# A change to a kernel

A Trainium2 kernel in raw Bass. Each change is traced through the code before it is run; then its result is given, and at the end why.

## The inputs

The reference program's inputs, by name, type and shape:

~~~text
x: float32 [4, 512, 288]
cond_1152: float32 [4, 288]
L0_cond_P: float32 [288, 64]
L0_cond_W: float32 [2016, 288]
L0_cond_b: float32 [2016]
L1_cond_W_qkv: float32 [288, 864]
L1_cond_b_qkv: float32 [864]
L1_cond_W_proj: float32 [288, 288]
L1_cond_b_proj: float32 [288]
L1_cond_W_fc1: float32 [288, 1152]
L1_cond_b_fc1: float32 [1152]
L1_cond_W_fc2: float32 [1152, 288]
L1_cond_b_fc2: float32 [288]
L1_cond_W_ada: float32 [288, 1728]
L1_cond_b_ada: float32 [1728]
L2_cond_w_qkv: float32 [288, 864]
L2_cond_b_qkv: float32 [864]
L2_cond_w_proj: float32 [288, 288]
L2_cond_b_proj: float32 [288]
L2_cond_qn_g: float32 [18]
L2_cond_qn_b: float32 [18]
L2_cond_kn_g: float32 [18]
L2_cond_kn_b: float32 [18]
L2_cond_w1: float32 [288, 1152]
L2_cond_b1: float32 [1152]
L2_cond_w2: float32 [1152, 288]
L2_cond_b2: float32 [288]
L2_cond_w_ada: float32 [288, 1728]
L2_cond_b_ada: float32 [1728]
L3_cond_w_adaln: float32 [288, 1728]
L3_cond_b_adaln: float32 [1728]
L3_cond_w_qkv: float32 [288, 864]
L3_cond_b_qkv: float32 [864]
L3_cond_w_proj: float32 [288, 288]
L3_cond_b_proj: float32 [288]
L3_cond_w_gate: float32 [288, 4]
L3_cond_w1: float32 [4, 288, 1152]
L3_cond_b1: float32 [4, 1152]
L3_cond_w2: float32 [4, 1152, 288]
L3_cond_b2: float32 [4, 288]
~~~

## The kernel

This version passes the check below. Parts that the changes do not touch are left out, as marked.

~~~python
from contextlib import ExitStack
import math
import numpy as np
import concourse.bass as bass
from concourse import mybir
F32 = mybir.dt.float32
F32R = mybir.dt.float32r
U32 = mybir.dt.uint32
ALU = mybir.AluOpType
ACT = mybir.ActivationFunctionType
AX = mybir.AxisListType.X
B, N, C = 4, 512, 288
H, HD = 16, 18
FF = 4 * C
D = 64
LAYERS = 3
EXPERTS = (1, 1, 4)
TT = N // 128
FT = FF // 128
QT = 5
QROWS = (126, 126, 126, 126, 72)
SCALE = float(HD) ** -0.5
LN_EPS, QK_EPS = 1e-6, 1e-5
VW = HD + 1
PASSES = ((0, 0), (1, 1), (0, 2), (1, 3), (2, 0), (3, 1), (4, 4))
KROWS = (128, 128, 128, 128, 96)
BROW = 96
QROWK = (128, 128, 128, 128, BROW + 2)
QR1, QR2, QROW, HALF = HD, 2 * HD, 3 * HD, 64
STEPS = 4 * B
SQUARINGS, DEGREE = 14, 6
ROUNDS = DEGREE - 1 + SQUARINGS
EARLY = 2
LAST, SEL = LAYERS - 1, B - 1
TG = 3
TN = 128 * TG
GROUPED = (2 * SEL * N + EXPERTS[-1] * (TN - 1)) // TN
FRONT = EXPERTS[-1]
WINDOWS = (B, B, GROUPED + EXPERTS[-1])
WBASE = [sum(WINDOWS[:l]) for l in range(LAYERS + 1)]
REGION = SEL * N
XROWS = (EXPERTS[-1] + 1) * REGION
CW = C + 64
PAY = CW + 8
FAR = 65536.0
PLACED = 16 * 8
CONSTS = 35
LEAD = 3
SKP = 2048
AW = C + C // 2
PTICKS = 31
def ticks():
    seq = [("p", 0, i, 0) for i in range(PTICKS)]
    starts_a, starts_m = [], []
    for l in range(LAYERS):
        starts_a.append(len(seq))
        seq += [("a", l, s, u) for s in range(STEPS) for u in range(8)]
        starts_m.append(len(seq))
        tiles = WINDOWS[l] * FT
        seq += [("m", l, n, half) for n in range(tiles + 2) for half in range(2)]
    return seq, starts_a, starts_m
TICKS, AT, MT = ticks()
PIECES = [("wq", 0, 0, c) for c in range(3)]
for _l in range(LAYERS):
    PIECES += [("w1", _l, 0, c) for c in range(3)] + [("w2", _l, 0, c) for c in range(3)]
    if _l + 1 < LAYERS:
        PIECES += [("wq", _l + 1, 0, c) for c in range(3)]
for _v in range(1, WINDOWS[-1]):
    PIECES += [("w1", LAST, _v, c) for c in range(3)] + [("w2", LAST, _v, c) for c in range(3)]
PIECE = {key: n for n, key in enumerate(PIECES)}
PIECE_DMAS = {("wq", 2): 4, ("w1", 2): 3}
THREE = PIECE["w1", LAST, 2, 0]
def raw_slot(n):
    return n % 2 if n < THREE else (n - THREE) % 3
def raw_total(n):
    return 16 * sum(PIECE_DMAS.get((PIECES[i][0], PIECES[i][3]), 1) for i in range(n + 1) if raw_slot(i) == raw_slot(n))
def slot_before(n):
    return max([i + 1 for i in range(n) if raw_slot(i) == raw_slot(n)], default=0)
def attention_window(l, b):
    y, z, y2 = b + 1, b - 1, b + 2
    out = [(0, "agate", l, b, 0)]
    for g in range(4):
        s = 4 * b + g
        if s + 1 < STEPS:
            out.append((8 * g, "max", l, s + 1, 0))
        if s > 0:
            out += [(8 * g + 1, "out", l, s - 1, 0), (8 * g + (3 if g == 0 else 7), "turn", l, s - 1, 0)]
    if z >= 0:
        turns = (10, 12, 18, 20) if l == 1 else (6, 10, 14, 18)
        out += [(t, "proj", l, z, k) for k, t in enumerate(turns)]
    if y < B:
        if l != 1:
            out += [(t, "place", l, y, g) for g, t in enumerate((8, 16, 24, 32))]
            out += [(t, "qk", l, y, j) for j, t in enumerate((2, 4, 12, 20, 22))]
            out += [(t, "v", l, y, k) for k, t in enumerate((1, 9, 17, 25))]
        else:
            out += [(t, "place", l, y, g) for g, t in enumerate((9, 16, 24, 32))]
            for k, t in enumerate((1, 2, 3, 5)):
                out += [(t, "tok", l, y, TT + k), (t + 2, "var", l, y, TT + k)]
            out += [(7, "root", l, y, 1), (9, "inverse", l, y, 1)]
            out += [(t, "qk", l, y, j) for j, t in enumerate((6, 7, 14, 17, 27))]
            out += [(t, "v", l, y, k) for k, t in enumerate((4, 11, 15, 22))]
    if y2 < B:
        out += [(4 + t, "stats1", l, y2, t) for t in range(TT)]
        out += [(12 if l == 1 else 18, "mean1", l, y2, 0)]
        out += [(t, "ln1", l, y2, c) for c, t in enumerate((23, 25, 26) if l == 1 else (26, 27, 29))]
        if l == 1:
            for k, t in enumerate((28, 29, 30, 31)):
                out += [(t, "tok", l, y2, k), (t + 2, "var", l, y2, k)]
            out += [(33, "root", l, y2, 0), (35, "inverse", l, y2, 0)]
    if b == 0:
        out += [(2, "wp", l, 0, 0)] if l > 0 else []
    if b == 1:
        out += [(2, "mlpc", l, 0, 0)]
    if (l, b) == (LAST, 1):
        out += [(6, "setup", l, 0, 0)]
    if b == B - 1:
        out += [(2 + t, "stats2", l, 0, t) for t in range(TT)] + [(12, "mean2", l, 0, 0)]
        out += [(t, "ln2", l, 0, c) for c, t in enumerate((21, 23, 25))]
        first = PIECE["w1", l, 0, 0]
        out += [(t, "load", l, first + q, 0) for q, t in enumerate((0, 0, 5, 9, 13, 17))]
        out += [(4 + 4 * q, "split", l, first + q, 0) for q in range(6)]
        if l + 1 < LAYERS:
            out += [(t, "load", l, PIECE["wq", l + 1, 0, 0] + q, 0) for q, t in enumerate((21, 26))]
        else:
            out += [(10, "wg", l, 0, 0)]
    return out
def leaving(l):
    out = [(2, "out", l, STEPS - 1, 0), (4, "turn", l, STEPS - 1, 0)]
    out += [(6 + 2 * t, "proj", l, B - 1, t) for t in range(TT)] + [(15, "b2", l, 0, 0)]
    out += [(t // 2, "stats2", l, 1, t) for t in range(TT)] + [(2, "mean2", l, 1, 0)]
    return out + [(t, "ln2", l, 1, c) for c, t in enumerate((9, 11, 13))]
def dense_window(l, v):
    n = l + 1
    out = [(4, "fin", l, v - 1, 0)] if v > 0 else []
    if v == 0:
        out += leaving(l)
        out += [(8, "load", l, PIECE["wq", n, 0, 2], 0)]
        for c in range(3):
            out += [(4 + 5 * c, "centre", n, c, 0)] if n == 1 else []
            out += [(5 + 5 * c, "split", n, PIECE["wq", n, 0, c], 0)]
        out += [(17, "bias", n, 0, 0)]
    if v == 1:
        out += [(0, "ones", n, 0, 0)]
        out += [(t // 2, "stats2", l, 2, t) for t in range(TT)] + [(2, "mean2", l, 2, 0)]
        out += [(t, "ln2", l, 2, c) for c, t in enumerate((7, 9, 11))]
        out += [(10 + t // 2, "stats1", n, 0, t) for t in range(TT)] + [(12, "mean1", n, 0, 0)]
        out += [(t, "ln1", n, 0, c) for c, t in enumerate((17, 19, 21))]
    if v == 2:
        out += [(0, "vones", n, 0, 0)]
        out += [(t // 2, "stats2", l, 3, t) for t in range(TT)] + [(3, "mean2", l, 3, 0)]
        if n != 1:
            out += [(t, "ln2", l, 3, c) for c, t in enumerate((8, 10, 12))]
            out += [(t, "qk", n, 0, j) for j, t in enumerate((5, 7, 9, 13, 15))]
            out += [(t, "place", n, 0, g) for g, t in enumerate((9, 11))]
            out += [(16, "v", n, 0, 0), (17, "v", n, 0, 1)]
            out += [(14 + w, "warm", n, w, 0) for w in range(4)]
        else:
            out += [(t, "ln2", l, 3, c) for c, t in enumerate((10, 12, 14))]
            for k, t in enumerate((5, 6, 7, 8, 9, 11, 13, 15)):
                out += [(t, "tok", n, 0, k), (t + 2, "var", n, 0, k)]
            out += [(10, "root", n, 0, 0), (12, "inverse", n, 0, 0), (17, "root", n, 0, 1), (19, "inverse", n, 0, 1)]
            out += [(15, "qk", n, 0, 0), (16, "qk", n, 0, 1)]
            out += [(t, "place", n, 0, g) for g, t in enumerate((18, 25))]
    if v == 3:
        if n != 1:
            out += [(0, "v", n, 0, 2), (1, "v", n, 0, 3)]
            out += [(w - 4, "warm", n, w, 0) for w in range(4, 16)]
            out += [(6, "max", n, 0, 0)]
            out += [(5 + t // 2, "stats1", n, 1, t) for t in range(TT)] + [(7, "mean1", n, 1, 0)]
            out += [(t, "ln1", n, 1, c) for c, t in enumerate((12, 14, 16))]
        else:
            out += [(t, "v", n, 0, t) for t in range(TT)]
            out += [(t, "qk", n, 0, j) for j, t in ((2, 5), (3, 7), (4, 8))]
            out += [(4 + w, "warm", n, w, 0) for w in range(16)]
            out += [(14, "max", n, 0, 0)]
            out += [(3 + t // 2, "stats1", n, 1, t) for t in range(TT)] + [(5, "mean1", n, 1, 0)]
            out += [(t, "ln1", n, 1, c) for c, t in enumerate((10, 11, 12))]
            for k, t in enumerate((15, 16, 17, 18)):
                out += [(t, "tok", n, 1, k), (t + 2, "var", n, 1, k)]
            out += [(20, "root", n, 1, 0), (22, "inverse", n, 1, 0)]
        out += [(21, "fin", l, 3, 0)]
        out += [(18, "place", n, 0, 2), (18, "place", n, 0, 3)]
    return out
def acc(U):
    return TT * min(U, WBASE[LAST] + FRONT) + TG * max(U - WBASE[LAST] - FRONT, 0)
def tile_of(v):
    return v - FRONT if FRONT <= v < FRONT + GROUPED else None
def expert_of(v):
    return v
def grouped_window(l, v):
    out = [(4, "fin", l, v - 1, 0)] if v > 0 else []
    i = v - FRONT
    if v > 0 and tile_of(v - 1) is not None:
        out += [(4, "yadd", l, i - 1, 0)]
    if v == 0:
        out += leaving(l)
        for b, gate, turn, power, place, weight, move in ((0, 14, 15, 16, None, 18, None), (1, 17, 19, 21, 22, 23, 30),
                                                          (2, 30, 32, 35, 35, 41, 42), (3, 43, 45, 47, 48, 50, 51)):
            out += [(gate, "gate", l, b, 0), (turn, "gturn", l, b, 0), (power, "gexp", l, b, 0), (weight, "weigh", l, b, 0)]
            if b > 0:
                out += [(place, "rank", l, b, 0), (move, "scatter", l, b, 0)]
        out += [(4, "modrow", l, 1, 0), (12, "mod", l, 1, 0), (18, "modrow", l, 2, 0), (29, "mod", l, 2, 0),
                (31, "modrow", l, 3, 0), (38, "mod", l, 3, 0), (50, "table", l, 0, 0)]
        out += [(16 + t // 2, "stats2", l, 2, t) for t in range(TT)] + [(18, "mean2", l, 2, 0)]
        out += [(24 + 2 * c, "ln2", l, 2, c) for c in range(3)]
        out += [(26 + t // 2, "stats2", l, 3, t) for t in range(TT)] + [(28, "mean2", l, 3, 0)]
        out += [(36 + 2 * c, "ln2", l, 3, c) for c in range(3)]
        out += [(17, "init", l, b, 0) for b in range(1, B)]
    if v + 1 < WINDOWS[l]:
        first = PIECE["w1", l, v + 1, 0]
        loads = {0: (-2, -2, 4, 6, 9, 11), 1: (0, 1, 2, 8, 10, 12), 2: (-3, -2, -1, 8, 10, 11)}.get(v, (-3, -2, -1, 8, 10, 12))
        out += [(t, "load", l, first + q, 0) for q, t in enumerate(loads)]
        out += [(t, "split", l, first + q, 0) for q, t in enumerate((5, 7, 9, 12, 14, 16) if v > 0 else (1, 3, 7, 9, 12, 15))]
        out += [(9 if v > 0 else 16, "side", l, v + 1, 0)]
    if i == -1:
        out += [(4, "xg", l, 0, 0), (14, "ext", l, 0, 0)] + [(11 + 2 * c, "lng", l, 0, c) for c in range(3)]
    if i == 0:
        out += [(6, "init", l, 0, 0)]
    if 0 <= i < GROUPED - 1:
        out += [(1, "xg", l, i + 1, 0), (14, "ext", l, i + 1, 0)] + [(11 + 2 * c, "lng", l, i + 1, c) for c in range(3)]
    if i >= 0:
        out += [(6 + 2 * t, "gsum", l, i, t) for t in range(TG)]
    if v == WINDOWS[l] - 1:
        out += [(21, "fin", l, v, 0), (21, "yadd", l, i, 0)]
    return out
def opening():
    out = [(0, "ones", 0, 0, 0), (0, "vones", 0, 0, 0)]
    out += [(2 + g, "onerow", 0, 0, g) for g in range(4)]
    out += [(0, "ym", 0, 0, 0), (1, "l0", 0, 0, 0), (1, "add", 0, 0, 0)]
    out += [(1, "stats1", 0, 0, t) for t in range(TT)] + [(1, "mean1", 0, 0, 0), (2, "add", 0, 1, 0)]
    out += [(t, "ln1", 0, 0, c) for c, t in enumerate((5, 6, 7))]
    out += [(t, "qk", 0, 0, j) for j, t in enumerate((8, 9, 13, 14, 18))]
    out += [(t, "v", 0, 0, k) for k, t in enumerate((10, 11, 16, 21))]
    out += [(12, "ym", 0, 1, 0), (12, "l0", 0, 1, 0), (12, "add", 0, 2, 0), (12, "add", 0, 3, 0)]
    out += [(13, "stats1", 0, 1, t) for t in range(TT)] + [(14, "mean1", 0, 1, 0)]
    out += [(t, "place", 0, 0, g) for g, t in enumerate((11, 17, 20, 24))]
    out += [(t, "warm", 0, w, 0) for w, t in enumerate((15, 15, 16, 17, 18, 19, 20, 21, 23, 24, 25, 26, 27, 28, 29, 30))]
    out += [(t, "ln1", 0, 1, c) for c, t in enumerate((24, 26, 28))]
    return out + [(22, "max", 0, 0, 0)]
def items():
    out = [(t, *key) for t, *key in opening()]
    for l in range(LAYERS):
        for b in range(B):
            out += [(AT[l] + 32 * b + t, *key) for t, *key in attention_window(l, b)]
        for v in range(WINDOWS[l]):
            rows = dense_window(l, v) if l < LAST else grouped_window(l, v)
            out += [(MT[l] + 2 * FT * v + t, *key) for t, *key in rows]
    for t, kind, l, b, k in [x for x in out if x[1] in ("mean1", "mean2")]:
        out += [(t + 3 + (i if TICKS[t][0] == "a" else 0), "scale", l, b, TT * (kind == "mean2") + i) for i in range(TT)]
    return sorted(out, key=lambda x: x[0])
ITEMS = items()
ON_BANK = ("ln1", "ln2", "lng", "qk", "tok", "v", "max", "proj", "gate", "gturn", "rank")
def number(kinds):
    return {tuple(key): n for n, key in enumerate(key for t, *key in ITEMS if key[0] in kinds)}
MISC = number(ON_BANK)
HELD = number(("ln1", "ln2", "lng", "qk"))
HELD_KEYS = list(HELD)
NORM = number(("mean1", "mean2"))
NORM_KEYS = list(NORM)
QKS = number(("qk",))
QK_KEYS = list(QKS)
TOK = number(("tok",))
ROOT = number(("root",))
def row_bank(l, s, i):
    if s >= 2:
        return 3 + (16 * (s - 2) + i) % 3
    if l == 0 and s == 0:
        return (5, 6, 0, 1, 2)[i % 5]
    return 5 + i % 2
def hidden_bank(l, s):
    ahead = l == LAST
    return 5 if s == 1 or ahead and s % 2 == 1 else 4
def piece_window(l, v):
    return v if l == LAST else 0
def row_room(l, s, i):
    k = 16 * s + i
    before = [m for m in range(k) if row_bank(l, m // 16, m % 16) == row_bank(l, s, i)]
    return before[-1] + 1 if before else 0
LAG = {
    "PE": dict(ym=0, l0=0, ln1=0, ln2=0, qk=0, tok=0, v=0, max=0, proj=0, gate=0, gturn=0, rank=0, lng=0, warm=0),
    "ACT": dict(ym=0, scale=0, root=1, ln1=0, ln2=0, lng=0, gate=0, qk=0, tok=0, max=0, split=0, bias=0, wg=0),
    "DVE": dict(add=0, inverse=0, stats1=0, stats2=0, mean1=0, mean2=0, v=0, proj=0, out=0, turn=0, warm=0, var=0, root=0, centre=0, fin=0,
                gturn=0, weigh=0, rank=0, table=0, mod=0, split=1, ext=0, gsum=0),
    "POOL": dict(gexp=0, setup=0, scatter=0, yadd=0, mean1=1, mean2=1, ln1=1, ln2=1, lng=1, qk=1, out=1, proj=1, tok=1, root=2, split=1, centre=1, fin=1, wg=1,
                 ones=0, vones=0),
    "SP": dict(onerow=0, qk=2, max=1, place=0, load=0, wp=0, agate=0, mlpc=0, b2=0,
               modrow=0, xg=0, side=0, init=0),
}
def in_parts(t, kind, l):
    return TICKS[t][0] == "a" and (kind == "proj" or kind == "qk" and l != 1)
def agenda(engine):
    out = [[] for _ in TICKS]
    for t, *key in ITEMS:
        if key[0] not in LAG[engine]:
            continue
        at, parts = t + LAG[engine][key[0]], in_parts(t, key[0], key[1])
        if engine == "PE":
            out[at].append((*key, (0, 1) if not parts else (0,)))
            if parts:
                out[at + 1].append((*key, (1,)))
        else:
            out[min(at + parts, len(TICKS) - 1)].append(tuple(key))
    return out
def query_unit(i):
    return i // 8, 1 - i % 2, i % 8 // 2
def key_unit(u):
    return u % 4 // 2, u % 2, u // 4
def build(nc, a, out):
    with ExitStack() as ctx:
        start = nc.sbuf_base + (-nc.sbuf_base) % 32
        def at(offset, name, shape, dt=F32):
            return nc.alloc_sbuf_tensor_at(name, shape, dt, offset=start + offset)
        ps = ctx.enter_context(nc.psum_tensor("ps", [128, 8, 512], F32))
        sk_rows = nc.dram_tensor("sk_rows", (B, SKP), F32)
        gate_rows = nc.dram_tensor("gate_rows", (LAYERS, B, 2, C), F32).ap()
        heads_t = nc.dram_tensor("heads_t", (B, 2 * H, 2, HD, N), F32).ap()
        mod_rows = nc.dram_tensor("mod_rows", (B, 2, CW), F32).ap()
        tok_rows = nc.dram_tensor("tok_rows", (XROWS, PAY), F32).ap()
# ... lines 320 to 324 left out
        QK = at(o_qk, "QK", [128, 4, 2, 2, N], F32R)
        stage = at(o_stage, "stage", [126, 2, 2, N], F32R)
        WQ = at(o_wq, "WQ", [128, 5, 3 * C], F32R)
        V = at(o_v, "V", [128, 2, TT, 320])
        HQ = at(o_hq, "HQ", [128, 5, N], F32R)
# ... lines 330 to 333 left out
        G = at(o_pr, "G", [128, 3, 2, N], F32R)
        GL = at(o_qk, "GL", [128, FT - 3, 2, N], F32R)
        g32 = at(o_pr + 12288, "g32", [128, 2, N])
        raw = at(o_raw, "raw", [128, 2, FF])
        QN = at(o_raw, "QN", [128, TT, 2 * C])
        WP = at(o_wp, "WP", [128, 4, C])
# ... lines 340 to 342 left out
        XG = [at(o_qk + 43776 + 5760 * z, f"XG{z}", [128, TT, PAY]) for z in range(2)]
        modr = at(o_qk + 43776 + 11520, "modr", [128, 2, CW])
        def hq(b):
            return HQ if b else HQ0
        def hm(l, b):
            return ((HQ, HMv, HQ, HMq) if l < LAST else (HQ, HMv, HQ0, HMv))[b]
        def window_x(l, v):
            if l < LAST:
                return hm(l, v), ("ln2", l, v, 2)
            i = tile_of(v)
            return (hm(l, 0), ("ln2", l, 0, 2)) if i is None else (tile_x(i), ("lng", l, i, 2))
        def tile_x(i):
            return (HQ0, HMv)[i % 2]
        mrow = W1[0][96:112, 4, 0:256].rearrange("p (z n) -> p z n", z=2)
        here = [o_rest]
        def rest(name, shape, dt=F32):
            n = 4
            for x in shape[1:]:
                n *= x
            here[0] += n + (-n) % 32
            return at(here[0] - n - (-n) % 32, name, shape, dt)
        X = rest("X", [128, B * TT, C])
# ... lines 365 to 419 left out
        before = rest("before", [128, 4])
# ... lines 421 to 429 left out
        def early(where, name, shape):
            n = 4
            for x in shape[1:]:
                n *= x
            spot = spots[where]
            spot[0] += n + (-n) % 32
            assert spot[0] <= spot[1], name
            return at(spot[0] - n - (-n) % 32, name, shape)
        WA = [at(o, f"WA{l}", [128, 3, 6 * C]) for l, o in enumerate((o_qk, o_w1, o_w2))]
        YT = early("late", "YT", [128, 2, N])
        YM = early("late", "YM", [128, 2, N])
        PT = early("late", "PT", [128, C])
        Mid = early("late", "Mid", [128, 2, D])
        Wsk = early("high", "Wsk", [128, 3, SKP])
        XT = [early("high", "XT", [128, 2, 3, N]), at(o_v, "XT1", [128, 2, 3, N])]
        EX = early("high", "EX", [128, 2, 2, 2, D])
        EM = early("high", "EM", [128, 2, 2, 2, D])
        skrow = early("high", "skrow", [128, N])
        arow = early("high", "arow", [128, 2, AW])
        BB = early("low", "BB", [128, 2, 2, D])
# ... lines 450 to 453 left out
        GT = early("low", "GT", [128, 2 * D])
# ... lines 455 to 463 left out
        RG = early("low", "RG", [128, 4, D + LEAD])
        G2 = early("low", "G2", [128, 4, 2 * D])
        W = early("low", "W", [128, 2 * D])
        SH = early("low", "SH", [128, D + LEAD])
        roots = early("low", "roots", [128, D + LEAD, 2])
        rootd = early("low", "rootd", [128, D])
        NB = early("low", "NB", [128, D])
        small = early("low", "small", [128, 8])
        halves = early("low", "halves", [128, 2])
        RT = early("low", "RT", [128, D])
        Up = early("low", "Up", [128, 2, D])
        X1 = early("low", "X1", [128, 2, D])
        def half(b):
            return slice(D * (b % 2), D * (b % 2) + D)
        def sem(name):
            return ctx.enter_context(nc.semaphore(name))
# ... lines 480 to 593 left out
        def step():
            steps[0] += 1
            return steps[0]
        pool_steps = [0]
        def pool_step():
            pool_steps[0] += 1
            return pool_steps[0]
        def phase_end(eng):
            eng.sem_inc(phase_over, 1)
        def parts(dst, c):
            if c < 2:
                return dst[:, c, :], dst[:, 2 + c, :], slice(0, 128)
            return dst[0:96, 4, :], dst[32:64, 4, :], slice(32, 64)
        def bc3(ap, n):
            return ap.unsqueeze(1).broadcast_to([ap.shape[0], n, ap.shape[1]])
        def target(kind, l, i):
            return hq(i) if kind == "ln1" else hm(l, i) if kind == "ln2" else tile_x(i)
        def hq_over(l, b):
            ends = [("v", l, b, TT - 1), ("tok", l, b, 2 * TT - 1) if l == 1 else ("qk", l, b, QT - 1)]
            return max(MISC[k] for k in ends) + 1
        def proj_over(l, b):
            return MISC["proj", l, b, TT - 1] + 1
        def turn_bank(z, t):
            return (1, 2, 3, 4)[t] if z == 0 else (5, 0, 6, 5)[t]
        def mlp_in_total(l):
            return 16 * ((1 + B) * (l + 1) + (4 if l == LAST else 0))
        def b2_total(l):
            return 16 * (l + 1)
        def b2_at(l, v):
            return b2row[:, 0, :] if l < LAST else agate[:, v % 2, :]
        def side_total(v):
            return 32 * ((v + 1) // 2)
        ALL_XS = 16 * 2 * TT * SEL
        FINAL = FT * (WBASE[LAYERS] - 1)
        ROUNDED = FT * WBASE[LAST]
        def wide_of(n):
            return N if n < FT * (WBASE[LAST] + FRONT) else TN
        def g_at(n):
            return GL[:, n - FINAL - 3] if n >= FINAL + 3 else G[:, n % 3]
        def raw_at(n):
            return raw[:, raw_slot(n), :] if raw_slot(n) < 2 else WP[:, :, :].rearrange("p g c -> p (g c)")
        def weights(n):
            kind, l, e, c = PIECES[n]
            src = raw_at(n)
            if kind == "w2":
                dst = W2[e % 2]
                return (dst[:, 0, 3 * c:3 * c + 3, :], dst[:, 1, 3 * c:3 * c + 3, :], slice(0, 128), slice(0, 128),
                        src[:, 0:3 * C].rearrange("p (t c) -> p t c", c=C))
            dst, cols, last = (WQ, 3 * C, BROW + 2) if kind == "wq" else (W1[e % 2], FF, 96)
            if c < 2:
                return dst[:, c, :], dst[:, 2 + c, :], slice(0, 128), slice(0, 128), src[:, 0:cols]
            return dst[0:last, 4, :], dst[64:last, 4, :], slice(0, last), slice(64, last), src[:, 0:cols]
        block = ctx.enter_context(nc.Block())
        @block.sync
        def _(sp):
# ... lines 649 to 654 left out
            def turned(b):
                p, z = divmod(b, 2)
                sp.dma_start(XT[p][:, z, 0:2, :], a["xT"][b, 0:256, :].rearrange("(c p) n -> p c n", p=128)).then_inc(xt_in[p], 16)
                sp.dma_start(XT[p][0:32, z, 2, :], a["xT"][b, 256:C, :]).then_inc(xt_in[p], 16)
# ... lines 659 to 664 left out
            def wide(src):
                return src.broadcast_to([128, C])
            experts = {v: expert_of(v) for v in range(WINDOWS[-1]) if tile_of(v) is None}
            experts[FRONT] = 0
            def expert(v):
                if v not in experts:
                    sp.wait_ge(table_ready, 1)
                    i = tile_of(v)
                    experts[v] = sp.value_load(tab[0:1, 0, i - 1:i], min_val=0, max_val=EXPERTS[-1] - 1)
                return experts[v]
# ... lines 675 to 731 left out
            def spill(l, b, j):
                key = ("qk", l, b, j)
                sp.wait_ge(low_done, HELD[key] + 1)
                z, n = QKS[key] % 2, QROWS[j] // HD
                for part in range(2):
                    sp.dma_start(heads_t[b, 7 * j:7 * j + n, part],
                                 stage[0:QROWS[j], z, part, :].bitcast(F32)).then_inc(heads_out[j], 16)
            def place(l, b, g):
                for j in range(8 * g // 7, (8 * g + 7) // 7 + 1):
                    sp.wait_ge(heads_out[j], 32 * (B * l + b + 1))
# ... lines 742 to 757 left out
            def one_rows(g):
                sp.wait_ge(ones_set, 1)
                for half in range(2):
                    row = HALF * half + QROW
                    sp.dma_start(QK[row:row + 1, g, 1, :, :].bitcast(F32),
                                 HQ[BROW:BROW + 1, 4, :].bitcast(F32).unsqueeze(1).broadcast_to([1, 2, N])).then_inc(qk_in[g], 16)
            def place_max(l, s):
                m = STEPS * l + s
                sp.wait_ge(misc_free, MISC["max", l, s, 0] + 1)
                for i in range(4):
                    row = HALF * (i // 2) + QROW
                    sp.dma_start(QK[row:row + 1, s % 4, 0, i % 2, :].bitcast(F32).rearrange("o (t n) -> o t n", t=TT),
                                 mrow[TT * i:TT * i + TT, m % 2, :].bitcast(F32)).then_inc(mrow_in[m % 2], 16)
# ... lines 771 to 797 left out
            def mod_load(b):
                sp.wait_ge(mod_out, 96)
                if b == 1:
                    sp.wait_ge(misc_full, hq_over(LAST, B - 1))
                else:
                    sp.wait_ge(mod_done, b - 1)
                for r in range(2):
                    sp.dma_start(modr[:, r, :], mod_rows[b, r:r + 1, :].broadcast_to([128, CW])).then_inc(modr_in, 16)
            def tile_load(l, v):
                sp.wait_ge(xs_out, ALL_XS)
                if v >= 2:
                    sp.wait_ge(misc_full, MISC["lng", l, v - 2, 2] + 1)
                    sp.wait_ge(ext_ready, v - 1)
                row = 0
                if v > 0:
                    sp.wait_ge(table_ready, 1)
                    row = sp.value_load(tab[0:1, 1, v - 1:v], min_val=0, max_val=XROWS - TN)
                sp.dma_start(XG[v % 2][:, 0:TG, :], tok_rows[bass.ds(row, TN), :].rearrange("(t p) c -> p t c", p=128)).then_inc(xg_in[v % 2], 16)
            def first_rows(b):
                if b > 0:
                    sp.wait_ge(proj_done, STEPS * LAST + TT * (b + 1))
                    done = init_out
                else:
                    sp.wait_ge(out_ready, TT)
                    done = out_done
                sp.dma_start(out[b].rearrange("(t p) c -> p t c", p=128), X[:, TT * b:TT * b + TT, :]).then_inc(done, 16)
            def side_load(l, v):
                sp.wait_ge(misc_free, proj_over(l, B - 1))
                if v >= 4:
                    sp.wait_ge(f_free, FT * (WBASE[l] + v - 3))
                if v >= 2:
                    sp.wait_ge(acc_free, acc(WBASE[l] + v - 1))
                x = expert(v)
                sp.dma_start(b1col[:, v % 4, :], a[f"b1_{l}"][bass.ds(x * 128, 128), :]).then_inc(side_in[v % 2], 16)
                sp.dma_start(b2_at(l, v), wide(a[f"b2_{l}"][bass.ds(x, 1)])).then_inc(side_in[v % 2], 16)
            for todo in agenda("SP"):
                for kind, l, i, k in todo:
                    if kind == "qk":
                        spill(l, i, k)
                    elif kind == "place":
                        place(l, i, k)
                    elif kind == "max":
                        place_max(l, i)
# ... lines 841 to 858 left out
        def _(pool):
# ... lines 860 to 917 left out
            def root_pair(t):
                pool.wait_ge(g_copied, t + 1)
                p = t + LEAD
                pool.tensor_tensor(roots[D:128, p, :], RG[D:128, t % 4, p:p + 1].broadcast_to([D, 2]), halves[D:128, :],
                                   ALU.pow).then_inc(root_ready, 1)
                pool.wait_ge(root_ready, t + 1)
            def low_weights(n):
                hi, lo, rows, low, src = weights(n)
                pool.wait_ge(raw_hi, n + 1)
                high = hi if low.start == 0 else hi[64:low.stop]
                pool.tensor_tensor(lo, src[low], high.bitcast(F32), ALU.subtract).then_inc(raw_lo, 1)
                pool.wait_ge(raw_lo, n + 1)
# ... lines 930 to 935 left out
            def norm(key):
                i = NORM[key]
                pool.wait_ge(var_ready, TT * (i + 1))
                pool.tensor_scalar(var4[:, :], mv[:, :, 1], LN_EPS, None, ALU.add).then_inc(pool_done, 1)
                pool.wait_ge(pool_done, pool_step())
                pool.tensor_tensor(rstd[:, :], var4[:, :], neghalf[:, 0:TT], ALU.pow).then_inc(pool_done, 1)
                pool.wait_ge(pool_done, pool_step())
                pool.tensor_tensor(shift[:, :], mv[:, :, 0], rstd[:, :], ALU.mult).then_inc(pool_done, 1)
                pool.wait_ge(pool_done, pool_step())
                pool.tensor_scalar(shift[:, :], shift[:, :], -1.0, None, ALU.mult).then_inc(rstd_ready, 1)
                pool.wait_ge(rstd_ready, i + 1)
            def per_head(x):
                return x.unsqueeze(2).broadcast_to([x.shape[0], x.shape[1], HD])
            def work(kind, l, i, k):
# ... lines 950 to 983 left out
                elif kind == "proj":
# ... lines 985 to 987 left out
                    pool.wait_ge(proj_done, p + 1)
                elif kind == "tok":
                    n = TOK[key]
                    x = QN[:, k % TT, C * (k // TT):C * (k // TT) + C]
# ... lines 992 to 995 left out
                    pool.wait_ge(tok_sq, n + 1)
                elif kind == "root":
                    n = ROOT[key]
                    pool.wait_ge(inv_set, n + 1)
# ... lines 1000 to 1060 left out
                elif l < LAST:
                    U = WBASE[l] + i
# ... lines 1063 to 1074 left out
        def _(dve):
# ... lines 1076 to 1134 left out
            def add_unit(r):
                one = (unit if r < DEGREE - 1 else unit2)
                dve.wait_ge(exp_ev, r + 1)
                dve.tensor_tensor(EM[:, r % 2].rearrange("p x b j -> p (x b) j"), EX[:, r % 2].rearrange("p x b j -> p (x b) j"),
                                  one[:, :].unsqueeze(1).broadcast_to([128, 4, D]), ALU.add).then_inc(exp_add, 1)
            def low_third(n, k):
                hi, lo, rows, low, src = weights(n)
                dve.wait_ge(raw_hi, n + 1)
                high, at = (hi if low.start == 0 else hi[64:low.stop]), slice(C * k, C * k + C)
                ins = dve.tensor_tensor(lo[:, at], src[low][:, at], high[:, at].bitcast(F32), ALU.subtract)
                if k == 2:
                    ins.then_inc(raw_lo, 1)
            def skew_mask():
                dve.wait_ge(skew_in, 64)
                dve.wait_ge(consts, CONSTS)
                dve.tensor_tensor(Up[:, :, :], Up[:, :, :], bc3(mask[:, :], 2), ALU.mult).then_inc(up_ready, 1)
            def skew_turn():
                dve.wait_ge(skew_t, 1)
                dve.wait_ge(up_ready, 1)
                dve.scalar_tensor_tensor(out=Up[:, :, :].rearrange("p b j -> p (b j)"), in0=ps[:, 6, 0:2 * D], scalar=-1.0,
                                         in1=Up[:, :, :].rearrange("p b j -> p (b j)"), op0=ALU.mult, op1=ALU.add).then_inc(skew_sum, 1)
# ... lines 1156 to 1178 left out
            def back_done(n):
                U, ft = divmod(n, FT)
                if ft < FT - 1:
                    dve.wait_ge(g_used, (FT - 1) * U + ft + 1)
                else:
                    dve.wait_ge(acc_full, acc(U + 1))
            def negmax_unit(l, s, i):
                n = 16 * (STEPS * l + s) + i
                m = STEPS * l + s
                if i == 0 and m >= 2:
                    dve.wait_ge(misc_full, MISC["max", (m - 2) // STEPS, (m - 2) % STEPS, 0] + 1)
                dve.wait_ge(a_full, n + 1)
                pair, half, t = query_unit(i)
                h = 2 * half + pair
                dve.tensor_reduce(negmax[:, m % 2, h, t:t + 1], ps[:, row_bank(l, s, i), :],
                                  AX, ALU.max, negate=True).then_inc(a_free, 1)
            def finish(l, v):
                U = WBASE[l] + v
# ... lines 1197 to 1356 left out
                def w(i, j):
                    p = pairs.index((i, j))
                    return wins[:, :, p:p + 1]
# ... lines 1360 to 1407 left out
            def work(kind, l, i, k):
# ... lines 1409 to 1457 left out
                elif kind == "proj":
# ... lines 1459 to 1464 left out
                    dve.tensor_tensor(ptmp[:, p % 2, :], ps[:, 7, 0:C], agate[:, n % 2, :], ALU.mult).then_inc(misc_free, 1)
                elif kind == "var":
                    n = TOK["tok", l, i, k]
                    dve.wait_ge(tok_sq, n + 1)
                    if n % TT == 0 and n >= 2 * TT:
                        dve.wait_ge(inv_set, n // TT - 1)
                    dve.tensor_reduce(qvar[:, n // TT % 2, k % TT, :], squares[:, :].rearrange("p (h e) -> p h e", e=HD),
                                      AX, ALU.add).then_inc(tok_var, 1)
                elif kind == "root":
                    dve.wait_ge(tok_var, TT * (ROOT[key] + 1))
                    v = qvar[:, ROOT[key] % 2, :, :]
                    dve.tensor_scalar(v, v, 1.0 / HD, QK_EPS, ALU.mult, ALU.add).then_inc(var_set, 1)
                elif kind == "centre":
# ... lines 1478 to 1481 left out
                    dve.tensor_reduce(csum[rows], raw[rows, n % 2, 0:2 * C].rearrange("p (h e) -> p h e", e=HD),
                                      AX, ALU.add).then_inc(sums, 1)
                elif kind == "inverse":
                    n = ROOT["root", l, i, k]
                    r, t, v = qroot[:, 0, :, :], qroot[:, 1, :, :], qvar[:, n % 2, :, :]
                    dve.wait_ge(root_set, n + 1)
# ... lines 1488 to 1547 left out
        def _(act):
# ... lines 1549 to 1564 left out
            def bias_row(l):
                n = PIECE["wq", l, 0, 2]
                act.wait_ge(raw_lo, n + 1)
                act.activation(WQ[BROW:BROW + 1, 4, :], raw[BROW:BROW + 1, n % 2, 0:3 * C], ACT.Copy).then_inc(bias_set, 1)
            act.wait_ge(p_in, 16 * 4)
            act.activation(cexp[:, :, :], ccol[:, :, :], ACT.Exp, scale=-1.0).then_inc(silu_exp, 1)
            def row_scale(t):
                act.wait_ge(root_ready, t + 1)
                p = t + LEAD
                act.wait_ge(gt_upd, t + 1)
                act.activation(G2[D:128, t % 4, p + 1:D + LEAD], RG[D:128, t % 4, p + 1:D + LEAD], ACT.Copy,
                               scale=roots[D:128, p, 1:2]).then_inc(g_scaled, 1)
            def skew_copy():
                act.wait_ge(skew_mm, 1)
                act.activation(skrow[:, :], ps[:, 6, :], ACT.Copy).then_inc(skew_ev, 1)
            def skew_spread():
                act.wait_ge(skew_sum, 1)
                sc = 2.0 ** -SQUARINGS
                for i, x in enumerate((sc, -sc)):
                    ins = act.activation(EX[:, 0, i], Up[:, :, :], ACT.Copy, scale=x / DEGREE)
                ins.then_inc(exp_ev, 1)
                for i, x in enumerate((sc, -sc)):
                    act.activation(BB[:, i], Up[:, :, :], ACT.Copy, scale=x).then_inc(skew_done, 1)
            def y_copy(p):
                act.wait_ge(y_mm, p + 1)
                act.activation(YT[:, p, :], ps[:, 5, :], ACT.Copy).then_inc(y_ev, 1)
            def exp_copy(r):
                k = 1.0 / (DEGREE - 1 - r) if r < DEGREE - 1 else 1.0
                act.wait_ge(exp_mm, 2 * r + 2)
                act.activation(EX[:, (r + 1) % 2].rearrange("p x b j -> p (x b j)"), ps[:, 6, 0:4 * D], ACT.Copy, scale=k).then_inc(exp_ev, 1)
            def row_copy(l):
                act.wait_ge(arow_mm, l + 1)
                if l >= 2:
                    act.wait_ge(gate_out[l - 2], 64)
                    act.wait_ge(turn_mm, l - 1)
                act.activation(arow[:, l % 2, :], ps[:, 5, 0:AW], ACT.Copy).then_inc(arow_ev, 1)
            def column_copy(l):
                act.wait_ge(turn_mm, l + 1)
                act.activation(ada[:, l, 0:2].rearrange("p c v b -> p (c v b)"), ps[:, 4, 0:8 * B], ACT.Copy)
                act.activation(ada[0:96, l, 2].rearrange("p v b -> p (v b)"), ps[0:96, 4, 8 * B:12 * B], ACT.Copy).then_inc(turn_ev, 1)
            def last_part(kind, args):
                return {"y": (1, 2), "skew": (1, 2), "arow": (1, 2)}.get(kind, ()) in ((), tuple(args[-2:]))
# ... lines 1607 to 1621 left out
            def hold(key):
                h = HELD[key]
                if h >= 2:
                    act.wait_ge(low_done, h - 1)
                return act32[:, h % 2, :]
# ... lines 1627 to 1668 left out
            def work(kind, l, i, k):
# ... lines 1670 to 1681 left out
                if kind == "scale":
                    scale_rows(("mean1" if k < TT else "mean2", l, i, 0), k % TT)
                    return
                if kind == "root":
                    act.wait_ge(var_set, ROOT[key] + 1)
                    act.activation(qroot[:, 1, :, :], qvar[:, ROOT[key] % 2, :, :], ACT.Sqrt).then_inc(root_set, 1)
# ... lines 1688 to 1695 left out
                if kind == "max":
# ... lines 1697 to 1700 left out
                    act.activation(mrow[:, m % 2, :], bank[0:16, 0:128], ACT.Copy).then_inc(misc_free, 1)
                elif kind == "tok":
                    if i == 0:
                        act.wait_ge(raw_lo, PIECE["wq", l, 0, 2] + 1)
# ... lines 1705 to 1749 left out
            def exp_unit(l, s, u):
                n, v = 16 * (STEPS * l + s) + u, 4 * (STEPS * l + s) + u // 4
                act.wait_ge(b_full, n + 1)
                if u % 4 == 0 and v >= 2:
                    act.wait_ge(av_done, v - 1)
                pair, half, t = key_unit(u)
                act.activation(Pr[:, t % 2, 2 * half + pair, :], ps[:, (16 * s + u) % 3, :], ACT.Exp, scale=SCALE).then_inc(b_free, 1)
# ... lines 1757 to 1791 left out
        def _(pe):
            mm = pe.matmul
            KD = (128, 128, 32)
# ... lines 1795 to 1799 left out
            def spread(j):
                pe.wait_ge(gt_upd, j + 1)
                end, lower = min(j + 1 + D, 2 * D), D - LEAD + j
                if j < D:
                    mm(ps[0:D, 0, j:end], ident[0:D, j:j + 1].broadcast_to([D, D]), GT[0:D, j:end], start=True, stop=True)
                mm(ps[D:128, 0, j:end], ident[D:128, lower:lower + 1].broadcast_to([D, D]), GT[D:128, j:end],
                   start=True, stop=True).then_inc(spread_done, 1)
            def y_product(p, n, c):
                pe.wait_ge(xt_in[p], 16 * 4)
                if p > 0:
                    pe.wait_ge(y_ev, p)
                for z in range(2):
                    ins = mm(ps[half(z), 5, 256 * n:256 * n + 256], Psb[0:KD[c], c, :], XT[p][0:KD[c], z, c, 256 * n:256 * n + 256],
                             start=c == 0, stop=c == 2)
                if (n, c) == (1, 2):
                    ins.then_inc(y_mm, 1)
            def skew_rows(n, c):
                pe.wait_ge(w_in, 32)
                pe.wait_ge(silu_done, 2)
                rows = (128, 128, 33)[c]
                for g in range(4):
                    at = N * g + 256 * n
                    ins = mm(ps[32 * g:32 * g + 32, 6, 256 * n:256 * n + 256], csil[0:rows, c, :], Wsk[0:rows, c, at:at + 256],
                             start=c == 0, stop=c == 2)
                if (n, c) == (1, 2):
                    ins.then_inc(skew_mm, 1)
            def skew_transpose():
                pe.wait_ge(up_ready, 1)
                pe.wait_ge(skew_ev, 1)
                for p in range(2):
                    for z in range(2):
                        ins = mm(ps[half(z), 6, D * p:D * p + D], Up[half(z), p, :], unit[half(z), :], start=True, stop=True)
                ins.then_inc(skew_t, 1)
# ... lines 1833 to 1845 left out
            def row_product(l, n, c):
                pe.wait_ge(ada_in[l], 32)
                pe.wait_ge(y_ev, 2)
                if l > 0:
                    pe.wait_ge(arow_ev, l)
                rows, w = (128, 128, 34)[c], AW // 2
                for g in range(4):
                    ins = mm(ps[32 * g:32 * g + 32, 5, w * n:w * n + w], csil[0:rows, c, :], WA[l][0:rows, c, AW * g + w * n:AW * g + w * n + w],
                             start=c == 0, stop=c == 2)
                if (n, c) == (1, 2):
                    ins.then_inc(arow_mm, 1)
            def turn_columns(l):
                pe.wait_ge(arow_ev, l + 1)
                if l > 0:
                    pe.wait_ge(turn_ev, l)
                for c in range(3):
                    for r in range(1 if c < 2 else 3):
                        rows = 128 if c < 2 else 32
                        ins = mm(ps[32 * r:32 * r + rows, 4, 4 * B * c:4 * B * c + 4 * B], arow[:, l % 2, 128 * c:128 * c + rows], pick[:, :],
                                 start=True, stop=True)
                ins.then_inc(turn_mm, 1)
# ... lines 1867 to 1894 left out
            def seven(o, lhs, rhs, rows, parts=(0, 1)):
                for p in range(0 if 0 in parts else 4, 7 if 1 in parts else 4):
                    w, h = PASSES[p]
                    ins = mm(o, lhs(w, h, rows[w]), rhs(w, h, rows[w]), start=p == 0, stop=p == 6)
                return ins
# ... lines 1900 to 1962 left out
            def back(l, s, tiles=None):
# ... lines 1964 to 1966 left out
                U = WBASE[l] + v
# ... lines 1968 to 1982 left out
            def work(kind, l, i, k, parts):
# ... lines 1984 to 2029 left out
                elif kind == "qk" and l == 1:
                    pe.wait_ge(qn_ready, TT * (ROOT["root", l, i, 0 if k < 2 else 1] + 1))
                    for t in range(TT):
                        ins = pe.transpose(bank[0:QROWS[k], 128 * t:128 * t + 128], QN[:, t, 126 * k:126 * k + QROWS[k]], ident[:, :])
                elif kind in ("qk", "tok", "v"):
                    pe.wait_ge(low_done, HELD["ln1", l, i, 2] + 1)
                    pe.wait_ge(bias_set, l + 1)
# ... lines 2037 to 2041 left out
                    else:
                        t, c = (k % TT, C * (k // TT)) if kind == "tok" else (k, 2 * C)
                        ins = seven(bank[:, 0:C], lambda w, h, r: x[0:r, h, 128 * t:128 * t + 128],
                                    lambda w, h, r: WQ[0:r, w, c:c + C], QROWK)
# ... lines 2046 to 2095 left out
def background_work():
    parts = [(n, c) for n in range(2) for c in range(3)]
    fixed = [(5 + i, "skew", *part) for i, part in enumerate(parts)] + [(16, "turn")]
    fixed += [(20 + 2 * r, "exp", r) for r in range(ROUNDS)]
    fixed += [(t, "high", n) for n, t in enumerate((27, 31, 45))] + [(t + 2 * k, "split", n, k) for n, t in enumerate((28, 34, 48)) for k in range(3)]
    fixed += [(55, "bias", 0)]
    free = [slot for slot in range(11, D + LEAD) if slot not in {slot for slot, kind, *args in fixed if kind in ("turn", "exp")}]
    rest = [("y", p, *part) for p in range(2) for part in parts]
    for l in range(LAYERS):
        rest += [("arow", l, *part) for part in parts] + [("acol", l)]
    return fixed + [(free[i * len(free) // len(rest)], *what) for i, what in enumerate(rest)]
BACKGROUND = sorted(background_work(), key=lambda x: x[0])
_INS = (["x", "xT", "P", "PT", "Wsk", "cond", "ada_w", "w_qkv", "b_qkv", "w_proj", "qkcol",
         "w_gate"] + [f"{n}_{l}" for l in range(LAYERS) for n in ("w1", "b1", "w2", "b2")])
def layout(inputs):
    g = {k: np.asarray(v) for k, v in inputs.items()}
    L = (dict(ada="L1_cond_W_ada", ba="L1_cond_b_ada", wq="L1_cond_W_qkv", bq="L1_cond_b_qkv", wp="L1_cond_W_proj",
# ... lines 2113 to 2135 left out
    for j, (qk, h) in enumerate(heads):
# ... lines 2137 to 2139 left out
    for l in range(LAYERS):
# ... lines 2141 to 2152 left out
        E = EXPERTS[l]
# ... lines 2154 to 2159 left out
def kernel(**inputs):
    import concourse.bacc as bacc
    from concourse.bass_utils import run_bass_kernel_spmd
    nc = bacc.Bacc("TRN2", target_bir_lowering=False, num_devices=1)
    data = layout(inputs)
    arrays = {f"in_{k}": data[k] for k in _INS}
    aps = {k: nc.dram_tensor(f"in_{k}", data[k].shape, F32, kind="ExternalInput").ap() for k in _INS}
    result = nc.dram_tensor("out_0", (B, N, C), F32, kind="ExternalOutput").ap()
    build(nc, aps, result)
    r = run_bass_kernel_spmd(nc, [arrays], core_ids=[0])
    return r.results[0]["out_0"]
~~~

## The check

Each version is built for the chip and then run in the instruction-level simulator with its race detector on. The run must end, and the outputs must be finite and agree with the reference within bounds. A version can fail by a data race, a semaphore race, a deadlock, NaN or inf, wrong values, a read of memory that it has not written, or a refusal by the build. The simulator fills memory that was never written with NaN and refuses most reads of bytes that still belong to an earlier tile.

## Change 1, to the kernel above

~~~diff
--- before.py
+++ after.py
@@ -94,12 +94,12 @@
             out += [(t, "qk", l, y, j) for j, t in enumerate((2, 4, 12, 20, 22))]
             out += [(t, "v", l, y, k) for k, t in enumerate((1, 9, 17, 25))]
         else:
-            out += [(t, "place", l, y, g) for g, t in enumerate((9, 16, 24, 32))]
-            for k, t in enumerate((1, 2, 3, 5)):
-                out += [(t, "tok", l, y, TT + k), (t + 2, "var", l, y, TT + k)]
-            out += [(7, "root", l, y, 1), (9, "inverse", l, y, 1)]
-            out += [(t, "qk", l, y, j) for j, t in enumerate((6, 7, 14, 17, 27))]
-            out += [(t, "v", l, y, k) for k, t in enumerate((4, 11, 15, 22))]
+            out += [(t, "place", l, y, g) for g, t in enumerate((10, 16, 24, 32))]
+            for k, t in enumerate((1, 2, 3, 4)):
+                out += [(t, "tok", l, y, TT + k), (t + 1, "var", l, y, TT + k)]
+            out += [(5, "root", l, y, 1), (7, "inverse", l, y, 1)]
+            out += [(t, "qk", l, y, j) for j, t in enumerate((5, 8, 14, 17, 27))]
+            out += [(t, "v", l, y, k) for k, t in enumerate((6, 12, 15, 22))]
     if y2 < B:
         out += [(4 + t, "stats1", l, y2, t) for t in range(TT)]
         out += [(12 if l == 1 else 18, "mean1", l, y2, 0)]
~~~

### Trace

1. The diff has one hunk, in the `l == 1` branch of `attention_window`, for item y = b+1:
 - `place` g=0 moves from 9 to 10 (SP; `heads_out`, `QK`).
 - The fourth `tok` moves from 5 to 4, and each `var` now comes one tick after its `tok`, not two (bank item, `QN`, `squares`, `qvar`; `tok_sq`, `tok_var`).
 - `root` moves 7→5 and `inverse` 9→7 (`var_set`, `root_set`, `inv_set`, `qn_ready`).
 - `qk` j=0 moves 6→5 and j=1 7→8 (bank item, `stage`).
 - `v` k=0 moves 4→6 and k=1 11→12 (bank item, `V`).
 No buffer, shape or index changes.

2. `var` at t+1: does the square exist by then? Pool has `tok=1`, so the square is at t+1, and DVE has `var=0`, so the reduction is at t+1 behind `dve.wait_ge(tok_sq, n + 1)`. Separate queues meet in that tick. The guard on reuse of `squares` is in lines left out of Pool's `tok`.

3. `root` at 5: DVE has `var` k=3 at 4+1=5, the same tick. `sorted` by tick is stable and the loop appends `var` before `root`, so the fourth `tok_var` increment precedes `dve.wait_ge(tok_var, TT * (ROOT[key] + 1))` in program order. ACT's root lands at 6, DVE's `inverse` at 7 behind `root_set`, and Pool's root at 7 behind `inv_set`. No cycle appears there.

4. `qk` j=0 at 5: PE waits on `qn_ready` for root 0 when k<2, and that root belongs to the previous window (33, with Pool at 35). Columns 0..125 and 126..251 lie below 288, so root 1 is not needed. j=2 stays at 14, well after Pool's root 1 at 7.

5. `place` g=0 at 10: it covers j in range(0, 2), so it needs `heads_out[1]`, which the spill of j=1 raises. SP has `qk=2`: 8+2=10. `agenda` walks items by tick, so the spill from tick 8 is appended to slot 10 before `place`. At 9 it would have stood in front of that spill; 10 is consistent. g=1 needs j=2: 14+2=16, unchanged and again appended first.

6. Bank users by tick in a middle window, l=1, b=1 or 2 (both y and z exist): max at 0, 8, 16, 24; tok 1–4; qk 5, 8, 14, 17, 27; v 6, 12, 15, 22; proj 10, 12, 18, 20. Two ticks now hold two items: 8 (max, qk) and 12 (proj, v). `in_parts` is false for qk with l=1, so tick 8 merely runs one whole item after another. `proj` in an "a" tick is in parts.

7. Tick 12 by hand, on PE. For `proj` k=1, `out[at].append((*key, (0,)))` goes to slot 12 and `out[at + 1].append((*key, (1,)))` to slot 13. `v` k=1 has parts (0, 1) and is appended to slot 12 after it, since the proj lines come first in `attention_window`. PE's order is therefore proj's first part, all of v, then proj's second part. Before the change, v at 11 followed the second part of proj from tick 10, appended to slot 11 first, so no item stood inside another.

8. Can v proceed inside proj? `MISC` numbers proj as m and v as m+1, and items hand over through the shared `misc_full` and `misc_free`. DVE's proj reads `ps[:, 7, 0:C]` and then raises `misc_free`; rows, hidden and turn functions name only banks 0–6. PE's wait before a bank item is in left-out lines, but consumers count with `MISC[...] + 1`, so v should need m+1 frees. The m+1st comes only from proj's reader, after proj's second part, which PE issues after v. PE would wait for itself.

9. DVE's side: proj goes to `min(at + parts, ...)` = 13 and v to 12, so DVE asks for v first and only then frees proj. That closes the same circle from the other engine. If PE had no such wait, v would overwrite the half-summed proj in a shared bank and the full counts would be swapped; that alternative is also a fault.

10. Steps 2 to 5 yield no fault on the printed lines. The finding is tick 12 in layer 1, windows b=1 and 2, first at b=1, independent of timing: v sits between the two parts of proj on an in-order queue. The forecast is a hang, with PE at v and DVE waiting for v's `misc_full`; the unseen PE wait is the remaining uncertainty.

Verdict before the run: it deadlocks (chance of passing: 4 in 100).

### Result

The version deadlocked.

~~~text
DeadlockException: Deadlock detected!
simulate(): machine quiescent with 12 timeline(s) still parked — deadlock:
  Core 0: PE waits for ACT, ACT waits for PE.
  Core 0: PE is stuck at I-19289 (EventSemaphore, just before kernel.py:1898): misc_free (Sem173) is 154 and must be >= 155. ACT I-11861 (Activation, kernel.py:1745) would add 1, but comes 8 instructions after I-11848, where ACT is stuck; 197 more instructions would add to it.
  Core 0: ACT is stuck at I-11848 (Activation, kernel.py:1756): b_full (Sem194) is 346 and must be >= 347. PE I-19299 (Matmult, kernel.py:1934) would add 1, but comes 9 instructions after I-19289, where PE is stuck; 421 more instructions would add to it.
  Core 0: PL is stuck at I-3266 (TensorScalarPtr, kernel.py:939): var_ready (Sem168) is 44 and must be >= 48. DVE I-6954 (BNStatsAggregate, kernel.py:1433) would add 1, but come
~~~

## Trying a fix

Steps 7 to 9 found this fault. Counting `MISC` puts window b=1's tick-12 `proj` at 154 and `v` at 155, matching PE's 154 against 155; ACT's `b_full` 347 is l=1, s=5, u=10. Repair must move `v` k=1 outside `proj`'s two slots; tick 11 follows the earlier `proj`.

~~~diff
--- before.py
+++ after.py
@@ -100,5 +100,5 @@
             out += [(5, "root", l, y, 1), (7, "inverse", l, y, 1)]
             out += [(t, "qk", l, y, j) for j, t in enumerate((5, 8, 14, 17, 27))]
-            out += [(t, "v", l, y, k) for k, t in enumerate((6, 12, 15, 22))]
+            out += [(t, "v", l, y, k) for k, t in enumerate((6, 11, 15, 22))]
     if y2 < B:
         out += [(4 + t, "stats1", l, y2, t) for t in range(TT)]
~~~

At tick 11 `v` is appended after the second part of the `proj` from tick 10 and before the `proj` of tick 12, so bank numbers and queue order agree on PE and DVE. The other moved ticks stay. Tick 8 with two items was already passed in window b=1, and later ticks are unchanged. A race over `squares` or `QN` in left-out lines remains the main risk, a small one. Chance of passing: 88 in 100.

The patched version passed the check.

The pass confirms that this one entry was the fault and that the other moved ticks hold in the simulator, tick 8's pair included; the patched version was not run on a chip. It cures the fault and gives up only the move of `v` k=1. "Repair must move `v` k=1 outside `proj`'s two slots" is too strong: at tick 13 it would follow the second part, and moving that `proj` to 13 would also separate them.

## Why change 1 failed

The rule comes from the code: no bank item may stand between the parts of a split item on PE, and no later-numbered one ahead of it on the engine that frees the bank. Before the change `v` k=1 stood between two whole `proj` items, with `qk` and `tok` of layer 1 never split. The adder on ACT that the message names is a bystander; the missing increment is DVE's. A chip would hang likewise, since the waits are circular on in-order queues (not run).

The trace in hindsight. The forecast was right. Steps 7 to 9 decided it, and the count confirms step 8's "should need m+1 frees", which settles the doubt about PE's left-out wait that steps 8 and 10 had inferred. Step 4 is false in one window: "that root belongs to the previous window (33, with Pool at 35)" holds for b=1 and 2, but at b=0 root 0 of item 1 is issued in the dense window at 20. Step 6's list omits, for b=1, `ln1` at 23, 25, 26 and `tok` at 28 to 31; its two doubled ticks still recount. Step 2 left the guard on `squares` open in left-out lines; the patched version keeps the shorter distance from `tok` to `var` and passed, race detector included.

To carry over. When a schedule move changes the tick of an item run in two parts, or of an item that shares its bank and counted free, check that no sharing item falls between the two parts on PE, and that none with a later number comes ahead of the split item on the engine that frees it.
